# A change to a kernel

A Trainium2 kernel in Tile for eight cores. Each change is traced through the code before it is run; then its result is given, and at the end why.

## The inputs

From the reference program:

~~~python
kernel_name = 'mk_seq_postln_d2_jaxref_r8_e1020f'
~~~

The reference program's inputs, by name, type and shape, before any split over the cores:

~~~text
L0_attn_x: bfloat16 [16, 512, 128]
L0_attn_k1: bfloat16 [16, 128]
L0_attn_k2: bfloat16 [16, 128]
L0_attn_k3: bfloat16 [16, 128]
L0_attn_a1: bfloat16 [16, 64, 1]
L0_attn_a2: bfloat16 [16, 64, 1]
L0_attn_b1: bfloat16 [16, 64, 1]
L0_attn_b2: bfloat16 [16, 64, 1]
L0_attn_c: bfloat16 [16, 64, 1]
L0_attn_value_weight: bfloat16 [16, 128, 64]
L0_attn_output_weight: bfloat16 [16, 128, 64]
L0_ffn_Wr: bfloat16 [128, 8]
L0_ffn_br: bfloat16 [8]
L0_ffn_W1: bfloat16 [8, 128, 256]
L0_ffn_b1: bfloat16 [8, 256]
L0_ffn_W2: bfloat16 [8, 256, 128]
L0_ffn_b2: bfloat16 [8, 128]
L1_attn_Wqkv: bfloat16 [384, 128]
L1_attn_Wout: bfloat16 [128, 128]
L1_attn_Wpos: bfloat16 [16, 4]
L1_attn_coeffs: bfloat16 [4, 101]
L1_ffn_gate_w: bfloat16 [8, 128]
L1_ffn_shared_gate: bfloat16 [256, 128]
L1_ffn_shared_up: bfloat16 [256, 128]
L1_ffn_shared_down: bfloat16 [128, 256]
L1_ffn_r_gate: bfloat16 [8, 256, 128]
L1_ffn_r_up: bfloat16 [8, 256, 128]
L1_ffn_r_down: bfloat16 [8, 128, 256]
~~~

## The kernel

This version passes the check below.

~~~python
import numpy as np
import concourse.bass as bass
from concourse import mybir
BF = mybir.dt.bfloat16
FH = mybir.dt.float16
F32 = mybir.dt.float32
ACT = mybir.ActivationFunctionType
OP = mybir.AluOpType
AX = mybir.AxisListType
def input_shard_spec():
    c8 = ("core_a", "core_b", "hbm")
    return {
        "L0_attn_x": (c8, None, None),
        "L0_attn_a1": (c8, None, None),
        "L0_attn_a2": (c8, None, None),
        "L0_attn_b1": (c8, None, None),
        "L0_attn_b2": (c8, None, None),
        "L0_attn_c": (c8, None, None),
    }
def _pos_matrix():
    proto = np.linspace(0.0, 1.0, 64).astype(np.float32)
    d = np.abs(np.arange(-511, 513))
    d[-1] = 511
    rel = d.astype(np.float32) / np.float32(511)
    idx = np.clip(np.round(rel * np.float32(63)).astype(np.int64), 0, 63)
    m = np.zeros((64, 1024), np.float32)
    for t in range(64):
        k = idx - t
        m[t] = np.where(k >= 0, proto[np.maximum(k, 0)], 0.0)
    return m.astype(np.float16)
def kernel(tc, ins, outs):
    nc = tc.nc
    out = outs[0]
    V, S, G, T, Q = nc.vector, nc.scalar, nc.gpsimd, nc.tensor, nc.sync
    with (
        tc.manual_schedule(engines={mybir.EngineType.SP}),
        tc.sbuf_pool(name="cst", bufs=1) as cst,
        tc.sbuf_pool(name="wrk", bufs=2) as wrk,
        tc.psum_pool(name="ps", bufs=2) as ps,
        tc.tile_pool(name="dr", bufs=1, space=bass.MemoryType.DRAM) as drp,
    ):
        def const(shape, dt, name):
            return cst.tile(shape, dt, name=name, tag=name)
        def work(shape, dt, name, bufs=2):
            return wrk.tile(shape, dt, name=name, tag=name, bufs=bufs)
        def pw(shape, dt, name):
            return ps.tile(shape, dt, name=name, tag="w", bufs=2)
        def pq(shape, dt, name):
            return ps.tile(shape, dt, name=name, tag="qk", bufs=2)
        def py(shape, dt, name):
            return ps.tile(shape, dt, name=name, tag="y", bufs=1)
        def pv(shape, dt, name):
            return ps.tile(shape, dt, name=name, tag="pv", bufs=1)
        class Stream:
            def __init__(self, name, big, y):
                self.n, self.big, self.y = name, big, y
                self.p = pq if big else pw
            def w(self, shape, dt, name, bufs=1):
                return wrk.tile(shape, dt, name=name, tag=name + self.n, bufs=bufs)
        ident = const([128, 128], BF, "ident")
        G.memset(ident[:], 1.0)
        G.affine_select(out=ident[:], in_=ident[:], pattern=[[-1, 128]], compare_op=OP.is_equal, fill=0.0, base=0, channel_multiplier=1)
        iotf = wrk.tile([128, 512], F32, name="iotf", tag="th", bufs=2)
        G.iota(iotf[:], [[1, 512]], base=0, channel_multiplier=0, allow_small_or_imprecise_dtypes=True)
        tri = const([128, 512], BF, "tri")
        G.memset(tri[:], 1.0)
        G.affine_select(out=tri[:], in_=tri[:], pattern=[[1, 512]], compare_op=OP.is_ge, fill=0.0, base=0, channel_multiplier=-1)
        identh = const([128, 128], FH, "identh")
        V.tensor_copy(identh[:], ident[:])
        ones1 = const([128, 128], BF, "ones1")
        V.memset(ones1[:], 1.0)
        iw = const([128, 4, 8], F32, "iw")
        G.iota(iw[:], [[0, 4], [-1, 8]], base=8, channel_multiplier=0, allow_small_or_imprecise_dtypes=True)
        pcol = const([128, 1], F32, "pcol")
        G.iota(pcol[:], [[0, 1]], base=8, channel_multiplier=-1, allow_small_or_imprecise_dtypes=True)
        mhalf = const([128, 4], F32, "mhalf")
        V.memset(mhalf[:], -0.5)
        rm = const([128, 16], F32, "rm")
        V.tensor_reduce(rm[:], ident[:].rearrange("p (h d) -> p h d", h=16), AX.X, OP.add)
        xin = ins["L0_attn_x"]
        xb = [const([128, 4, 128], BF, f"x{b}") for b in range(2)]
        sraw = const([5, 128], BF, "sraw")
        for i, n in enumerate(("a1", "b1", "a2", "b2", "c")):
            Q.dma_start(out=sraw[i : i + 1, :], in_=ins["L0_attn_" + n].rearrange("h p o -> o (h p)"))
        Q.dma_start(out=xb[0][:], in_=xin[0].rearrange("(t p) w -> p t w", p=128))
        kraw = const([48, 128], BF, "kraw")
        for i in range(3):
            S.dma_start(out=kraw[16 * i : 16 * i + 16, :], in_=ins[f"L0_attn_k{i + 1}"][:, :])
        warm = const([128, 1], F32, "warm")
        V.memset(warm[:], 0.0)
        S.activation(warm[:], warm[:], ACT.Sin)
        vw = const([128, 16, 64], BF, "vw")
        Q.dma_start(out=vw[:], in_=ins["L0_attn_value_weight"].rearrange("h w a -> w h a"))
        Q.dma_start(out=xb[1][:], in_=xin[1].rearrange("(t p) w -> p t w", p=128))
        owr = wrk.tile([128, 16, 64], BF, name="owr", tag="sl", bufs=2)
        Q.dma_start(out=owr[:], in_=ins["L0_attn_output_weight"].rearrange("h w a -> w h a"))
        cf = const([4, 64], BF, "cf")
        G.dma_start(out=cf[:], in_=ins["L1_attn_coeffs"][:, 0:64])
        wpT = const([4, 16], BF, "wpT")
        G.dma_start(out=wpT[:], in_=ins["L1_attn_Wpos"].rearrange("h f -> f h"), allow_slow_non_contiguous=True)
        posm = nc.inline_tensor(_pos_matrix())
        pm = wrk.tile([64, 1024], FH, name="pm", tag="th", bufs=2)
        G.dma_start(out=pm[:], in_=posm[:, :])
        wr = const([128, 8], BF, "wr")
        G.dma_start(out=wr[:], in_=ins["L0_ffn_Wr"][:, :])
        br = const([1, 8], BF, "br")
        G.dma_start(out=br[:], in_=ins["L0_ffn_br"][None, :])
        b1p = const([128, 256], BF, "b1p")
        V.memset(b1p[:], 0.0)
        b1r = b1p[0:8]
        G.dma_start(out=b1r, in_=ins["L0_ffn_b1"][:, :])
        b2 = const([128, 128], BF, "b2")
        V.memset(b2[:], 0.0)
        G.dma_start(out=b2[0:8, :], in_=ins["L0_ffn_b2"][:, :])
        w1 = const([128, 8, 128, 2], BF, "w1")
        w2 = const([128, 8, 2, 128], BF, "w2")
        wqr = const([128, 3, 128], BF, "wqr")
        wor = const([128, 128], BF, "wor")
        gwr = const([8, 128], BF, "gwr")
        graw = const([128, 9, 2, 128], BF, "graw")
        uraw = const([128, 9, 2, 128], BF, "uraw")
        draw = const([128, 9, 128, 2], BF, "draw")
        def load_w():
            Q.dma_start(out=w1[:], in_=ins["L0_ffn_W1"].rearrange("e d (p c) -> d e p c", c=2))
            Q.dma_start(out=w2[:], in_=ins["L0_ffn_W2"].rearrange("e (p c) d -> p e c d", c=2))
            Q.dma_start(out=wqr[:], in_=ins["L1_attn_Wqkv"].rearrange("(k p) d -> p k d", p=128))
            Q.dma_start(out=wor[:], in_=ins["L1_attn_Wout"][:, :])
            Q.dma_start(out=gwr[:], in_=ins["L1_ffn_gate_w"][:, :])
        def load_ffn1():
            Q.dma_start(out=graw[:, 0:8], in_=ins["L1_ffn_r_gate"].rearrange("e (p c) h -> p e c h", c=2))
            Q.dma_start(out=graw[:, 8], in_=ins["L1_ffn_shared_gate"].rearrange("(p c) h -> p c h", c=2))
            Q.dma_start(out=uraw[:, 0:8], in_=ins["L1_ffn_r_up"].rearrange("e (p c) h -> p e c h", c=2))
            Q.dma_start(out=uraw[:, 8], in_=ins["L1_ffn_shared_up"].rearrange("(p c) h -> p c h", c=2))
            Q.dma_start(out=draw[:, 0:8], in_=ins["L1_ffn_r_down"].rearrange("e h (p c) -> h e p c", c=2))
            Q.dma_start(out=draw[:, 8], in_=ins["L1_ffn_shared_down"].rearrange("h (p c) -> h p c", c=2))
        def evac(dst, src, eng):
            if eng is S:
                S.copy(dst, src)
            else:
                eng.tensor_copy(dst, src)
        def transposes(dst, srcs, ncol, eng=V, scale=None):
            n = len(srcs)
            for i in range(0, n, 4):
                m = min(4, n - i)
                p = pw([128, 4, ncol], BF, "tps")
                for j in range(m):
                    T.transpose(p[:, j, :], srcs[i + j], ident[0:ncol, 0:ncol])
                if scale is not None:
                    S.activation(dst[:, i : i + m, :], p[:, 0:m, :], ACT.Copy, scale=scale)
                else:
                    evac(dst[:, i : i + m, :], p[:, 0:m, :], eng)
                yield
        kT = const([128, 48], BF, "kT")
        for _ in transposes(kT[:].rearrange("p (o k) -> p o k", o=1), [kraw[:]], 48):
            pass
        owT = const([128, 8, 128], BF, "owT")
        def prep_ow():
            v = wrk.tile([128, 64, 16], BF, name="owp", tag="sl", bufs=2)
            G.tensor_copy(v[:], owr[:].rearrange("w h a -> w a h"))
            yield from transposes(owT, [v[:, 8 * k : 8 * k + 8, :].rearrange("p a h -> p (a h)") for k in range(8)], 128, S)
        eb = const([128, 16, 896], BF, "eb")
        fdr = drp.tile([16, 1024], BF, name="fdr")
        def prep_pos():
            wps = pw([64, 16], F32, "wps")
            T.matmul(wps[:], lhsT=cf[:], rhs=wpT[:], start=True, stop=True)
            wc = const([64, 16], FH, "wc")
            V.tensor_copy(wc[:], wps[:])
            zb = const([16, 1], F32, "zb")
            V.tensor_scalar(zb[:], sinv[1][0:16, 0:1], 0.0, None, OP.mult)
            fsb = wrk.tile([16, 1024], BF, name="fsb", tag="hr", bufs=1)
            for i in range(2):
                fps = pw([16, 512], F32, "fps")
                T.matmul(fps[:], lhsT=wc[:], rhs=pm[:, 512 * i : 512 * i + 512], start=True, stop=True)
                S.activation(fsb[:, 512 * i : 512 * i + 512], fps[:], ACT.Exp, bias=zb[:])
            Q.dma_start(out=fdr[:], in_=fsb[:])
        def load_eb():
            for h in range(16):
                a = fdr[h, 0:1023]
                src = bass.AP(a.tensor, a.offset, [[1, 128], [1, 896]])
                Q.dma_start(out=eb[:, h, :], in_=src)
        wT = const([128, 4, 128], BF, "wT")
        gwT = const([128, 8], BF, "gwT")
        def prep_attn1():
            p = pw([128, 4, 128], BF, "tps")
            for j in range(3):
                T.transpose(p[:, j, :], wqr[:, j, :], ident[:])
            T.transpose(p[:, 3, :], wor[:], ident[:])
            S.copy(wT[:], p[:])
            p2 = pw([128, 8], BF, "gwp")
            T.transpose(p2[:], gwr[:], ident[0:8, 0:8])
            S.copy(gwT[:], p2[:])
            yield
        gT = const([128, 18, 128], BF, "gT")
        uT = const([128, 18, 128], BF, "uT")
        dT = const([128, 18, 128], BF, "dT")
        def prep_ffn1():
            yield from transposes(gT, [graw[:, i // 2, i % 2, :] for i in range(18)], 128, S)
            yield from transposes(uT, [uraw[:, i // 2, i % 2, :] for i in range(18)], 128, S)
            yield from transposes(dT, [draw[:, i // 2, :, i % 2] for i in range(18)], 128, scale=0.5)
        def layernorm(c, s, o, nt, eng):
            st = c.w([128, 4, 6], F32, "st")
            mv = c.w([128, 4, 2], F32, "mv")
            rs = c.w([128, 4], F32, "rs")
            nm = c.w([128, 4], F32, "nm")
            for t in range(nt):
                V.bn_stats(st[:, t, :], s[:, t, :])
            for t in range(nt):
                V.bn_aggr(mv[:, t, :], st[:, t, :])
            ve = c.w([128, 4], F32, "ve")
            V.tensor_scalar(ve[:, 0:nt], mv[:, 0:nt, 1], 1e-5, None, OP.add)
            G.tensor_tensor(rs[:, 0:nt], ve[:, 0:nt], mhalf[:, 0:nt], OP.pow)
            if S in eng:
                V.scalar_tensor_tensor(nm[:, 0:nt], mv[:, 0:nt, 0], -1.0, rs[:, 0:nt], OP.mult, OP.mult)
            for t in range(nt):
                e = eng[t % len(eng)]
                if e is S:
                    S.activation(o[:, t, :], s[:, t, :], ACT.Identity, scale=rs[:, t : t + 1], bias=nm[:, t : t + 1])
                else:
                    e.tensor_scalar(o[:, t, :], s[:, t, :], mv[:, t, 0:1], rs[:, t : t + 1], OP.subtract, OP.mult)
        def transpose_x(c, dst, src, idn, dt, nt=4, eng=V):
            p = c.p([128, 4, 128], dt, "xtp")
            for t in range(nt):
                T.transpose(p[:, t, :], src[:, t, :], idn[:])
            evac(dst[:, 0 : 128 * nt].rearrange("p (t n) -> p t n", t=nt), p[:, 0:nt, :], eng)
        def xt_tile(c, name, dt):
            return wrk.tile([128, 512], dt, name=name, tag="xT" + c.n, bufs=2)
        vst = [wrk.tile([128, 4, 64, 16], BF, name=f"vs{b}", tag=("xm", "qz")[b], bufs=(1, 3)[b]) for b in range(2)]
        vs = [[vst[b][:, t] for t in range(4)] for b in range(2)]
        x0T = [const([128, 512], BF, f"x0T{b}") for b in range(2)]
        x2T = [const([128, 512], FH, f"x2T{b}") for b in range(2)]
        zs = [const([128, 4, 48], F32, f"zs{b}") for b in range(2)]
        def l0x(c, b):
            xT = x0T[b]
            transpose_x(c, xT, xb[b], ident, BF, eng=V if b == 0 else S)
            yield
            z = c.p([128, 4, 48], F32, "z")
            for t in range(4):
                T.matmul(z[:, t, :], lhsT=xT[:, 128 * t : 128 * t + 128], rhs=kT[:], start=True, stop=True)
            V.tensor_copy(zs[b][:, :, 0:16], z[:, :, 0:16])
            V.tensor_scalar(zs[b][:, :, 16:48], z[:, :, 16:48], 20.0, -20.0, OP.min, OP.max)
            yield
        def l0v(c, b):
            xT = x0T[b]
            nh = 16 if c.big else 8
            for t in range(4):
                for h0 in range(0, 16, nh):
                    p = c.p([128, nh, 64], F32, "vp")
                    for h in range(h0, h0 + nh, 8):
                        T.matmul(p[:, h - h0 : h - h0 + 8, :], lhsT=xT[:, 128 * t : 128 * t + 128], rhs=vw[:, h : h + 8, :], start=True, stop=True)
                    evac(vs[b][t][:, :, h0 : h0 + nh], p[:].rearrange("p h a -> p a h"), V if (t % 2 and b == 0) else S)
                    yield
        def l0b(c, b, x1):
            z = zs[b]
            if b == 0:
                V.tensor_copy(p1[:], gv[:, 0])
                V.tensor_scalar(p2c[:], gv[:, 1], 20.0, -20.0, OP.min, OP.max)
            zc = work([128, 2, 4, 16], F32, "zc")
            V.tensor_tensor(zc[:, 0], z[:, :, 0:16], p1[:].rearrange("p t r h -> p t (r h)"), OP.add)
            V.tensor_scalar(zc[:, 0], zc[:, 0], 20.0, -20.0, OP.min, OP.max)
            V.tensor_tensor(zc[:, 1], z[:, :, 16:32], z[:, :, 32:48], OP.subtract)
            V.tensor_tensor(zc[:, 1], zc[:, 1], p2c[:].rearrange("p t r h -> p t (r h)"), OP.subtract)
            cr = work([128, 2, 4, 16], BF, "cr")
            S.activation(cr[:], zc[:], ACT.Exp)
            yield
            den = c.p([128, 4, 16], F32, "den")
            for t in range(4):
                for u in range(t):
                    T.matmul(den[:, t, :], lhsT=ones1[:], rhs=cr[:, 0, u, :], start=(u == 0), stop=False)
                T.matmul(den[:, t, :], lhsT=tri[:, 0:128], rhs=cr[:, 0, t, :], start=(t == 0), stop=False)
                T.matmul(den[:, t, :], lhsT=ident[:], rhs=cr[:, 1, t, :], start=False, stop=True)
            cva = wrk.tile([128, 4, 64, 16], BF, name="cv", tag="every", bufs=1) if b == 0 else None
            cv, rv = [], []
            for t in range(4):
                c1 = cva[:, t] if b == 0 else wrk.tile([128, 64, 16], BF, name=f"cv{t}", tag="pr", bufs=6)[:]
                r1 = vs[b][t]
                V.tensor_tensor(c1, vs[b][t], cr[:, 0, t : t + 1, :].to_broadcast([128, 64, 16]), OP.mult)
                re = G if (b == 1 and t % 2 == 1) else V
                re.tensor_tensor(r1, vs[b][t], cr[:, 1, t : t + 1, :].to_broadcast([128, 64, 16]), OP.mult)
                cv.append(c1)
                rv.append(r1)
                if t == 0:
                    rd = work([128, 4, 16], F32, "rd")
                    V.reciprocal(rd[:], den[:])
                    rh = work([128, 4, 16], BF, "rh")
                    V.tensor_copy(rh[:], rd[:])
                    rdr = work([128, 2, 4, 8, 16], BF, "rdr")
                    V.tensor_copy(rdr[:, 0], rh[:].unsqueeze(2).to_broadcast([128, 4, 8, 16]))
                    V.tensor_tensor(rdr[:, 1], rd[:].unsqueeze(2).to_broadcast([128, 4, 8, 16]), rh[:].unsqueeze(2).to_broadcast([128, 4, 8, 16]), OP.subtract)
                    rdp = c.p([128, 512], F32, "rdp")
                    for u in range(4):
                        for j in range(2):
                            T.matmul(rdp[:, 128 * u : 128 * u + 128], lhsT=rdr[:, j, u].rearrange("p a h -> p (a h)"), rhs=ident[:], start=(j == 0), stop=(j == 1))
                    rden = work([128, 512], F32, "rden")
                    S.copy(rden[:], rdp[:])
                yield
            y = c.y([128, 4, 128], F32, "y0")
            for t in range(4):
                T.matmul(y[:, t, :], lhsT=x0T[b][:, 128 * t : 128 * t + 128], rhs=ident[:], start=(t == 0), stop=False, skip_group_check=True)
            nk = 2 if c.big else 1
            for k in range(0, 8, nk):
                p = c.p([128, nk, 512], F32, "cum")
                for j in range(nk):
                    for t in range(4):
                        T.matmul(p[:, j, 128 * t : 512], lhsT=cv[t][:, 8 * (k + j) : 8 * (k + j) + 8, :], rhs=tri[:, 0 : 512 - 128 * t],
                                 start=(t == 0), stop=False, skip_group_check=True)
                    for t in range(4):
                        T.matmul(p[:, j, 128 * t : 128 * t + 128], lhsT=rv[t][:, 8 * (k + j) : 8 * (k + j) + 8, :], rhs=ident[:],
                                 start=False, stop=(t == 3), skip_group_check=True)
                o = work([128, 2, 512], BF, "o0", bufs=3)
                V.tensor_tensor(o[:, 0:nk], p[:, 0:nk], rden[:].unsqueeze(1).to_broadcast([128, nk, 512]), OP.mult)
                for j in range(nk):
                    for t in range(4):
                        T.matmul(y[:, t, :], lhsT=o[:, j, 128 * t : 128 * t + 128], rhs=owT[:, k + j, :],
                                 start=False, stop=(k + j == 7), skip_group_check=True)
                yield
            layernorm(c, y, x1, 4, [V] if b == 0 else [S])
            yield
        def argmax8(c, l, nt):
            mx = c.w([128, 4], F32, "mx")
            V.tensor_reduce(mx[:, 0:nt], l[:, 0:nt, :], AX.X, OP.max)
            eq = c.w([128, 4, 8], F32, "eq")
            V.tensor_tensor(eq[:, 0:nt], l[:, 0:nt], mx[:, 0:nt].unsqueeze(2).to_broadcast([128, nt, 8]), OP.is_equal)
            V.tensor_tensor(eq[:, 0:nt], eq[:, 0:nt], iw[:, 0:nt], OP.mult)
            m2 = c.w([128, 4], FH, "m2")
            V.tensor_reduce(m2[:, 0:nt], eq[:, 0:nt], AX.X, OP.max)
            return mx, m2
        def bcast_T(c, col, nt, name):
            p = c.p([128, 512], F32, name)
            for t in range(nt):
                T.matmul(p[:, 128 * t : 128 * t + 128], lhsT=col[:, t : t + 1].to_broadcast([128, 128]), rhs=identh[:], start=True, stop=True)
            return p
        def ffn0(c, b, x1, x2, ln):
            xT = xt_tile(c, "x1T", FH)
            transpose_x(c, xT, x1, identh, FH)
            l = c.p([128, 4, 8], F32, "l0")
            for t in range(4):
                T.matmul(l[:, t, :], lhsT=xT[:, 128 * t : 128 * t + 128], rhs=wr[:], start=True, stop=False)
                T.matmul(l[:, t, :], lhsT=ones1[0:1, :], rhs=br[:], start=False, stop=True)
            mx, m2 = argmax8(c, l, 4)
            d = c.w([128, 4, 8], F32, "ld")
            V.tensor_tensor(d[:], l[:], mx[:].unsqueeze(2).to_broadcast([128, 4, 8]), OP.subtract)
            S.activation(d[:], d[:], ACT.Exp)
            yield
            ip = bcast_T(c, m2, 4, "idp")
            idx = work([128, 512], FH, "idx")
            V.tensor_copy(idx[:], ip[:])
            yield
            m = wrk.tile([128, 8, 512], FH, name="msk", tag="msk", bufs=1)
            xm = wrk.tile([128, 8, 512], FH, name="xm", tag="xm", bufs=1)
            for e in (6, 7, 0, 1, 2, 3, 4, 5):
                V.tensor_scalar(m[:, e, :], idx[:], float(8 - e), None, OP.is_equal)
                (G if e > 5 else V).tensor_tensor(xm[:, e, :], xT[:], m[:, e, :], OP.mult)
                if e % 4 == 1:
                    yield
            ohT = work([128, 512], BF, "ohT", bufs=1)
            V.tensor_scalar(ohT[:], idx[:], pcol[:], None, OP.is_equal)
            mp = c.w([128, 4], F32, "mp")
            V.tensor_reduce(mp[:], d[:], AX.X, OP.add)
            V.reciprocal(mp[:], mp[:])
            yield
            h = work([128, 2, 512], BF, "h0", bufs=1)
            pc = [c.p([128, 512], F32, "hp") for _ in range(2)]
            for e in (0, 1, 2, 3, 4, 5, 6, 7):
                for i in range(2):
                    T.matmul(pc[i][:], lhsT=w1[:, e, :, i], rhs=xm[:, e, :], start=(e == 0), stop=False)
                if e % 2:
                    yield
            for i in range(2):
                T.matmul(pc[i][:], lhsT=b1p[:].rearrange("k (p c) -> k p c", c=2)[:, :, i], rhs=ohT[:], start=False, stop=True)
                if i == 0 and c.big:
                    S.activation(h[:, i, :], pc[i][:], ACT.Relu)
                else:
                    V.tensor_scalar(h[:, i, :], pc[i][:], 0.0, None, OP.max)
            yield
            y = c.y([128, 4, 128], F32, "y1")
            for t in range(4):
                T.matmul(y[:, t, :], lhsT=ohT[:, 128 * t : 128 * t + 128], rhs=b2[:], start=(t == 0), stop=False, skip_group_check=True)
            for e in (0, 1, 2, 6, 3, 4, 5, 7):
                hm = work([128, 2, 512], BF, "hmg" if e > 5 else "hm", bufs=2)
                (G if e > 5 else V).tensor_tensor(hm[:], h[:], m[:, e : e + 1, :].to_broadcast([128, 2, 512]), OP.mult)
                for i in range(2):
                    for t in range(4):
                        T.matmul(y[:, t, :], lhsT=hm[:, i, 128 * t : 128 * t + 128], rhs=w2[:, e, i, :],
                                 start=False, stop=(e == 7 and i == 1), skip_group_check=True)
                yield
            s = work([128, 4, 128], F32, "s", bufs=1)
            for t in range(4):
                V.scalar_tensor_tensor(s[:, t, :], y[:, t, :], mp[:, t : t + 1], x1[:, t, :], OP.mult, OP.add)
            layernorm(c, s, x2, 4, ln)
            yield
        def qkv(c, b, x2, res, e1):
            xT = x2T[b]
            transpose_x(c, xT, x2, identh, FH, eng=e1)
            xR = xt_tile(c, "x2R", FH)
            V.tensor_copy(xR[:].rearrange("p (t n) -> p t n", t=4), xT[:].rearrange("p (t n) -> p t n", t=4)[:, :, ::-1])
            qT = work([128, 512], BF, "qT")
            kT_ = work([128, 512], BF, "kT_")
            qz = [work([128, 16, 256], BF, "qz", bufs=3) for _ in range(2)]
            va = work([128, 4, 16, 9], BF, "va")
            G.memset(va[:, :, :, 8:9], 1.0)
            yield
            p = c.p([128, 512], F32, "qp")
            T.matmul(p[:], lhsT=wT[:, 0, :], rhs=xT[:], start=True, stop=True)
            evac(qT[:], p[:], V)
            p = c.p([128, 512], F32, "qp")
            T.matmul(p[:], lhsT=wT[:, 1, :], rhs=xR[:], start=True, stop=True)
            evac(kT_[:], p[:], e1)
            yield
            for h in range(16):
                for qh in range(2):
                    (G if h % 4 == 3 else V).tensor_scalar(qz[qh][:, h, :], qT[:, 256 * qh : 256 * qh + 256], rm[:, h : h + 1], None, OP.mult)
                if h % 8 == 7:
                    yield
            p = c.p([128, 4, 128], F32, "vp1")
            for t in range(4):
                T.matmul(p[:, t, :], lhsT=xR[:, 128 * t : 128 * t + 128], rhs=wT[:, 2, :], start=True, stop=True)
            evac(va[:, :, :, 0:8], p[:].rearrange("p t (h d) -> p t h d", h=16), e1)
            res.extend((qz, kT_, va))
            yield
        SC = float(8.0 ** -0.5)
        cnt = [0]
        def attn(b, r, o1):
            qz, kT_, va = r
            for qh in range(2):
                acc = pv([128, 2, 16, 9], F32, "acc")
                first = True
                for gp in range(2):
                    for k in range(2):
                        h0 = 8 * gp + 4 * k
                        for jt in range(4):
                            s = pq([128, 4, 256], F32, "sc")
                            for i in (0, 2):
                                T.matmul(s[:, i : i + 2, :], lhsT=kT_[:, 128 * jt : 128 * jt + 128],
                                         rhs=qz[qh][:, h0 + i : h0 + i + 2, :], start=True, stop=True)
                            pr = work([128, 4, 256], BF, "pr", bufs=6)
                            S.activation(pr[:], s[:], ACT.Exp, scale=SC)
                            off = 384 - 128 * jt + 256 * qh
                            ebv = eb[:, h0 : h0 + 4, off : off + 256]
                            eng = G if cnt[0] % 4 == 3 else V
                            cnt[0] += 1
                            prv = pr[:]
                            eng.tensor_tensor(prv, prv, ebv, OP.mult)
                            for i in range(4):
                                for it in range(2):
                                    T.matmul(acc[:, it, h0 + i, :], lhsT=pr[:, i, 128 * it : 128 * it + 128], rhs=va[:, jt, h0 + i, :],
                                             start=first, stop=(jt == 3), skip_group_check=True)
                                    first = False
                            yield
                rc = work([128, 2, 16], F32, "rc")
                V.reciprocal(rc[:], acc[:, :, :, 8])
                V.tensor_tensor(o1[:, 2 * qh : 2 * qh + 2, :].rearrange("p t (h d) -> p t h d", h=16), acc[:, :, :, 0:8],
                                rc[:].unsqueeze(3).to_broadcast([128, 2, 16, 8]), OP.mult)
        def proj(c, b, o1, x3, t0, nt, eng):
            oT = xt_tile(c, "oT", BF)
            transpose_x(c, oT, o1[:, t0 : t0 + nt], ident, BF, nt)
            p = c.y([128, 4, 128], F32, "yp")
            for t in range(nt):
                T.matmul(p[:, t, :], lhsT=oT[:, 128 * t : 128 * t + 128], rhs=wT[:, 3, :], start=True, stop=False)
                T.matmul(p[:, t, :], lhsT=x2T[b][:, 128 * (t0 + t) : 128 * (t0 + t) + 128], rhs=identh[:], start=False, stop=True)
            layernorm(c, p, x3[:, t0 : t0 + nt], nt, eng)
            yield
        def ffn1(c, x3, fin, t0, nt, eng):
            n = 128 * nt
            x3v = x3[:, t0 : t0 + nt]
            xT = xt_tile(c, "x3T", FH)
            transpose_x(c, xT, x3v, identh, FH, nt)
            l = c.p([128, 4, 8], F32, "l1")
            for t in range(nt):
                T.matmul(l[:, t, :], lhsT=xT[:, 128 * t : 128 * t + 128], rhs=gwT[:], start=True, stop=True)
            mx, m2 = argmax8(c, l, nt)
            sg = c.w([128, 4], F32, "sg")
            S.activation(sg[:, 0:nt], mx[:, 0:nt], ACT.Tanh, scale=0.5)
            sgh = c.w([128, 4], FH, "sgh")
            V.tensor_scalar(sgh[:, 0:nt], sg[:, 0:nt], 0.5, 0.5, OP.mult, OP.add)
            yield
            ip = bcast_T(c, m2, nt, "idp")
            idx = work([128, 512], FH, "idx")
            V.tensor_copy(idx[:, 0:n], ip[:, 0:n])
            sp = bcast_T(c, sgh, nt, "scp")
            xsT = xt_tile(c, "xsT", FH)
            V.tensor_tensor(xsT[:, 0:n], xT[:, 0:n], sp[:, 0:n], OP.mult)
            m = wrk.tile([128, 8, 512], FH, name="msk", tag="msk", bufs=1)
            xm = wrk.tile([128, 8, 512], FH, name="xm", tag="xm", bufs=1)
            yield
            y = c.y([128, 4, 128], F32, "y2")
            for t in range(nt):
                T.matmul(y[:, t, :], lhsT=xT[:, 128 * t : 128 * t + 128], rhs=identh[:], start=(t == 0), stop=False, skip_group_check=True)
            def swiglu(ci, pairs, h):
                gp = c.p([128, 512], F32, "gp")
                up = c.p([128, 512], F32, "up")
                for i, (e, xx) in enumerate(pairs):
                    st, sp_ = i == 0, i == len(pairs) - 1
                    T.matmul(gp[:, 0:n], lhsT=gT[:, 2 * e + ci, :], rhs=xx, start=st, stop=sp_)
                    T.matmul(up[:, 0:n], lhsT=uT[:, 2 * e + ci, :], rhs=xx, start=st, stop=sp_)
                th = work([128, 512], F32, "th")
                S.activation(th[:, 0:n], gp[:, 0:n], ACT.Tanh, scale=0.5)
                sl = work([128, 512], F32, "sl")
                V.scalar_tensor_tensor(sl[:, 0:n], th[:, 0:n], 1.0, gp[:, 0:n], OP.add, OP.mult)
                V.tensor_tensor(h[:, ci, 0:n], sl[:, 0:n], up[:, 0:n], OP.mult)
            hs = work([128, 2, 512], BF, "h0", bufs=1)
            for ci in range(2):
                swiglu(ci, [(8, xT[:, 0:n])], hs)
                for e in range(4 * ci, 4 * ci + 4):
                    V.tensor_scalar(m[:, e, 0:n], idx[:, 0:n], float(8 - e), None, OP.is_equal)
                    (G if e % 4 == 3 else V).tensor_tensor(xm[:, e, 0:n], xsT[:, 0:n], m[:, e, 0:n], OP.mult)
                yield
            for ci in range(2):
                for t in range(nt):
                    T.matmul(y[:, t, :], lhsT=hs[:, ci, 128 * t : 128 * t + 128], rhs=dT[:, 16 + ci, :],
                             start=False, stop=False, skip_group_check=True)
            hr = work([128, 2, 512], BF, "hr", bufs=1)
            for ci in range(2):
                swiglu(ci, [(e, xm[:, e, 0:n]) for e in range(8)], hr)
                yield
            for e in (0, 1, 2, 6, 3, 4, 5, 7):
                hm = work([128, 2, 512], BF, "hmg" if e > 5 else "hm", bufs=2)
                (G if e > 5 and nt == 4 else V).tensor_tensor(hm[:, :, 0:n], hr[:, :, 0:n], m[:, e : e + 1, 0:n].to_broadcast([128, 2, n]), OP.mult)
                for ci in range(2):
                    for t in range(nt):
                        T.matmul(y[:, t, :], lhsT=hm[:, ci, 128 * t : 128 * t + 128], rhs=dT[:, 2 * e + ci, :],
                                 start=False, stop=(e == 7 and ci == 1), skip_group_check=True)
                yield
            layernorm(c, y, fin, nt, eng)
            yield
        def send(b, fin, t0, nt):
            ev_ = wrk.tile([128, 8, 512], BF, name="every", tag="every", bufs=1)[:, :, 0 : 128 * nt]
            with tc.collective(replica_groups=[list(range(8))], shared_outs=[ev_[:]], sems=1) as cc:
                (recv,) = cc.sems
                cc.remote_dma_broadcast_einops(ev_[:], fin[:, 0:nt].rearrange("p t w -> p (t w)"), remote_sem=recv, repeat="R p f -> S p R f")
                cc.wait_inc(recv, 16, acquire=[ev_[:]])
            o = out.rearrange("(r b) (t p) w -> b t p r w", b=2, p=128)[b]
            e = ev_[:].rearrange("p r (t w) -> t p r w", t=nt)
            for t in range(nt):
                (Q if t % 2 == 0 else S).dma_start(out=o[t0 + t], in_=e[t])
        def drive(main, side, k, drain=True):
            for _ in main:
                for _ in range(k):
                    next(side, None)
            if drain:
                for _ in side:
                    pass
        def run(g):
            for _ in g:
                pass
        def chain(*gs):
            for g in gs:
                yield from g
        x1 = [const([128, 4, 128], FH, f"x1_{b}") for b in range(2)]
        x2 = [const([128, 4, 128], FH, f"x2_{b}") for b in range(2)]
        x3 = [const([128, 4, 128], FH, f"x3_{b}") for b in range(2)]
        o1 = [const([128, 4, 128], BF, f"o1_{b}") for b in range(2)]
        fin = [const([128, 4, 128], BF, f"fin{i}") for i in range(3)]
        A = Stream("a", True, py)
        B = Stream("b", False, pv)
        C = Stream("b", False, py)
        def tail(c, b, f, t0, nt, e1, e2):
            yield from proj(c, b, o1[b], x3[b], t0, nt, e1)
            yield from ffn1(c, x3[b], fin[f], t0, nt, e2)
            send(b, fin[f], t0, nt)
        run(l0x(A, 0))
        MAGIC = 12582912.0
        TWOPI = 2 * np.pi
        abp = pq([128, 5], BF, "abp")
        T.transpose(abp[:], sraw[:], ident[0:5, 0:5])
        abf = const([128, 5], F32, "abf")
        V.tensor_scalar(abf[:, 0:4:2], abp[:, 0:4:2], float(1.0 / (511.0 * TWOPI)), None, OP.mult)
        V.tensor_scalar(abf[:, 1:4:2], abp[:, 1:4:2], float(1.0 / TWOPI), None, OP.mult)
        cblk = const([128, 2], FH, "cblk")
        V.memset(cblk[:], 0.0)
        sinv = []
        for f in range(2):
            sarg = wrk.tile([128, 512], F32, name="sarg", tag="pr", bufs=6)
            skk = wrk.tile([128, 512], F32, name="skk", tag="pr", bufs=6)
            sv = wrk.tile([128, 512], FH, name="sinv", tag="o0", bufs=3)
            V.tensor_scalar(sarg[:], iotf[:], abf[:, 2 * f : 2 * f + 1], abf[:, 2 * f + 1 : 2 * f + 2], OP.mult, OP.add)
            V.tensor_scalar(skk[:], sarg[:], MAGIC, None, OP.add)
            V.scalar_tensor_tensor(skk[:], skk[:], MAGIC, sarg[:], OP.subtract, OP.subtract)
            S.activation(sv[:], skk[:], ACT.Sin, scale=float(-TWOPI))
            sinv.append(sv)
        V.tensor_copy(cblk[0:64, 0:1], abp[0:64, 4:5])
        V.tensor_copy(cblk[64:128, 1:2], abp[64:128, 4:5])
        pps = pq([128, 4, 2, 2], F32, "pps")
        for f in range(2):
            for t in range(4):
                T.matmul(pps[:, t, f, :], lhsT=sinv[f][:, t * 128 : t * 128 + 128], rhs=cblk[:], start=True, stop=True)
        mine = const([128, 16], F32, "mine")
        V.tensor_copy(mine[:], pps[:].rearrange("p t f h -> p (t f h)"))
        gat = const([128, 8, 16], F32, "gat")
        with tc.collective(replica_groups=[list(range(8))], shared_outs=[gat[:]], sems=1) as cc:
            (recv,) = cc.sems
            cc.remote_dma_broadcast_einops(gat[:], mine[:], remote_sem=recv, repeat="R p f -> S p R f")
            cc.wait_inc(recv, 16, acquire=[gat[:]])
        gv = gat[:].rearrange("p r (t f h) -> p f t r h", t=4, f=2)
        p1 = const([128, 4, 8, 2], F32, "p1")
        p2c = const([128, 4, 8, 2], F32, "p2c")
        r0, r1 = [], []
        run(l0x(B, 1))
        run(l0v(A, 0))
        prep_pos()
        load_w()
        load_ffn1()
        load_eb()
        run(prep_ow())
        run(l0v(B, 1))
        run(prep_attn1())
        side = chain(l0b(B, 1, x1[1]), prep_ffn1())
        drive(l0b(A, 0, x1[0]), side, 1, False)
        drive(ffn0(A, 0, x1[0], x2[0], [V]), side, 1, False)
        drive(qkv(A, 0, x2[0], r0, S), side, 1, False)
        drive(attn(0, r0, o1[0]), chain(side, ffn0(C, 1, x1[1], x2[1], [V]), qkv(C, 1, x2[1], r1, V)), 1)
        side = tail(C, 0, 0, 0, 4, [V], [V])
        side2 = tail(C, 1, 1, 0, 2, [V], [V])
        for n, _ in enumerate(attn(1, r1, o1[1])):
            if n < 16:
                next(side, None)
            elif n == 16:
                run(side)
            else:
                next(side2, None)
        run(side2)
        run(tail(A, 1, 2, 2, 2, [V], [V]))
~~~

## The check

Each version is built for the chip and then run in the instruction-level simulator with its race detector on. The run must end, and the outputs must be finite and agree with the reference within bounds. A version can fail by a data race, a semaphore race, a deadlock, NaN or inf, wrong values, a read of memory that it has not written, or a refusal by the build. The simulator fills memory that was never written with NaN and refuses most reads of bytes that still belong to an earlier tile. Tile gives a tile its slot at its first write; tiles of one tag take their slots in the order in which the code first writes them, while other ready work may be reordered; a deadlock over slots is found when the kernel is built.

## Change 1, to the kernel above

~~~diff
--- before.py
+++ after.py
@@ -549,7 +549,7 @@
         x2 = [const([128, 4, 128], FH, f"x2_{b}") for b in range(2)]
         x3 = [const([128, 4, 128], FH, f"x3_{b}") for b in range(2)]
         o1 = [const([128, 4, 128], BF, f"o1_{b}") for b in range(2)]
-        fin = [const([128, 4, 128], BF, f"fin{i}") for i in range(3)]
+        fin = [const([128, 4, 128], BF, f"fin{i}") for i in range(4)]
         A = Stream("a", True, py)
         B = Stream("b", False, pv)
         C = Stream("b", False, py)
@@ -607,15 +607,17 @@
         drive(l0b(A, 0, x1[0]), side, 1, False)
         drive(ffn0(A, 0, x1[0], x2[0], [V]), side, 1, False)
         drive(qkv(A, 0, x2[0], r0, S), side, 1, False)
-        drive(attn(0, r0, o1[0]), chain(side, ffn0(C, 1, x1[1], x2[1], [V]), qkv(C, 1, x2[1], r1, V)), 1)
-        side = tail(C, 0, 0, 0, 4, [V], [V])
-        side2 = tail(C, 1, 1, 0, 2, [V], [V])
+        side = chain(side, ffn0(C, 1, x1[1], x2[1], [V]), qkv(C, 1, x2[1], r1, V), tail(C, 0, 0, 0, 2, [V], [V]))
+        for n, _ in enumerate(attn(0, r0, o1[0])):
+            next(side, None)
+            if n % 4 == 3:
+                next(side, None)
+        while not r1:
+            next(side)
+        side = chain(side, tail(C, 0, 1, 2, 2, [V], [V]), tail(C, 1, 2, 0, 2, [V], [V]))
         for n, _ in enumerate(attn(1, r1, o1[1])):
-            if n < 16:
+            next(side, None)
+            if n % 2 == 1:
                 next(side, None)
-            elif n == 16:
-                run(side)
-            else:
-                next(side2, None)
-        run(side2)
-        run(tail(A, 1, 2, 2, 2, [V], [V]))
+        run(side)
+        run(tail(A, 1, 3, 2, 2, [V], [V]))
~~~

### Trace

1. The diff, hunk by hunk.
 - `fin` grows from 3 to 4 const tiles of [128, 4, 128] BF, which adds 1 KiB per partition under its own tag.
 - The drive of `attn(0, ...)` becomes a loop. It takes one side step per trip, and a second when `n % 4 == 3`. The side chain gains `tail(C, 0, 0, 0, 2, ...)`.
 - `while not r1: next(side)` is new.
 - A second chain is built from the rest of the old one, `tail(C, 0, 1, 2, 2)` and `tail(C, 1, 2, 0, 2)`. It gets one step per trip of `attn(1, ...)`, and a second when `n % 2 == 1`.
 - `run(side)` and `tail(A, 1, 3, 2, 2)` end the kernel. The buffers concerned include `o1`, `x3`, `fin`, tags `msk`, `xm`, `h0`, `hr`, `every`, `xTb`, and PSUM tags `w`, `y`, `qk`, `pv`.

2. `fin` indices. The tails use `fin[0]`, `fin[1]`, `fin[2]`, `fin[3]`, each once. `layernorm(c, y, fin, nt, eng)` writes t = 0, 1, and `send` reads `fin[:, 0:nt]` with nt = 2, so only written columns are read. Output tiles: core b = 0 gets t0 = 0 and 2, b = 1 gets t0 = 0 and 2, so all eight are covered. This closes.

3. Is the old `side` empty when it enters the new chain?
 - `l0b` for B (not big, nk = 1) yields 1 + 4 + 8 + 1 = 14 times. `prep_ffn1` transposes 18 sources in groups of 4, so 5 yields, three times over: 15. The total is 29.
 - The drives call it once per main yield: `l0b(A)` 1 + 4 + 4 + 1 = 10.
 - `ffn0` yields 1 + 1 + 2 (e = 1 and 5) + 1 + 4 + 1 + 8 + 1 = 19.
 - `qkv` yields 1 + 1 + 2 + 1 = 5. That makes 34 calls, more than 29.
 The old side is exhausted, `gT`, `uT`, `dT` are written, and the new chain starts directly in `ffn0(C, 1, ...)`.

4. First loop, trip counts. `attn` yields 2 × 2 × 2 × 4 = 32 times, so n = 0..31. After trip n, the side calls number n + 1 + floor((n + 1)/4), and 40 after n = 31. `ffn0` takes calls 1 to 19 and `qkv` calls 20 to 24. Call 25 opens `tail(C, 0, 0, 0, 2)`. At n = 18 the count is 23; at n = 19 it reaches 25.

5. Does that tail read `o1[0][:, 0:2]` too early? `proj` runs `transpose_x(c, oT, o1[:, t0 : t0 + nt], ident, BF, nt)`. In `attn` the writer is `V.tensor_tensor(o1[:, 2 * qh : 2 * qh + 2, :]...`, which stands after the sixteen yields of one `qh`. For qh = 0 it is emitted between the yields n = 15 and n = 16. Call 25 is at n = 19, so the write precedes the read, and Tile orders the pair.

6. Slots of `qz` (three). `vst[1]` took one and the A `qkv` took two. The C `qkv` writes its tiles from call 22, at n = 17. Its second tile needs the slot of A's `qz[0]`, whose last reads are the `qh = 0` matmuls, emitted by n = 15. The first needs `vst[1]`, last read in `l0b(B)`, which is complete. No cycle arises here.

7. `while not r1`. `res.extend((qz, kT_, va))` runs within call 24, so `r1` is full and the loop body never runs.

8. Where the first tail stands afterwards. `proj` yields 1 time. `ffn1` yields 1 + 1 + 2 + 2 + 8 + 1 = 15. So a tail is 16 yields, followed by `send` without a yield. Calls 25 to 40 are exactly those 16; `send(0, fin[0], 0, 2)` is still outstanding.

9. Second loop, first trips. Call 1, at n = 0, resumes the old chain, emits that send, and moves on into `tail(C, 0, 1, 2, 2)`. It reads `o1[0][:, 2:4]`. The first `for` ran `attn(0)` to exhaustion, so the qh = 1 write has been emitted. This read is good. The tail takes calls 1 to 16.

10. Second loop, middle trip. Calls after trip n are n + 1 + floor((n + 1)/2).
 - n = 9: 10 + 5 = 15.
 - n = 10: 11 + 5 = 16, the last yield of the second tail.
 - n = 11: call 17 emits `send(0, fin[1], 2, 2)` and runs straight on into `tail(C, 1, 2, 0, 2)`.
 Is `o1[1][:, 0:2]` written by then? That tail's `proj` emits `T.transpose(p[:, t, :], src[:, t, :], idn[:])` with src = `o1[1][:, 0:2]`, t = 0, 1. `attn(1)` writes those columns between the yields n = 15 and n = 16, and n = 11 is before it.

11. Is there any earlier writer of `o1[1]`? `o1 = [const(...)]` only makes the tile. The single writer under that name is the `attn` line for b = 1, reached through `attn(1, r1, o1[1])`. No memset touches it, and its tag `o1_1` has one tile. So when the transpose is emitted, nothing has written its operand. Dependencies follow emission order, so the later `V.tensor_tensor` is ordered behind this read at most as a write after a read. It cannot supply the value.

12. Could a miscount save it? The read would be legal only at n = 16 or later. By the end of n = 15 there are 24 calls, so the third tail would have to open at call 25 or later, eight further yields than the count in steps 8 to 10 gives. The removed code held its own side to tail 0 for n < 16 and first stepped `side2` at n = 17; the new loop has no such gate. The order is fixed by Python, on every schedule.

13. Remaining places. `tail(A, 1, 3, 2, 2)` runs after `attn(1)` has ended, so `o1[1][:, 2:4]` is written. The tag `every` has one slot; each send writes it, waits with `acquire`, and stores it before the next send is emitted. With nt = 2, the `hmg` products move to VectorE, a legal elementwise op on SBUF. PSUM tags keep 2 + 4 + 1 + 1 = 8 banks, as in the Trainium skill's PSUM page of eight 2 KiB banks per partition. None of these adds a fault.

14. Weighing. One certain fault was found: at trip n = 11 of the second attention, TensorE transposes `o1[1][:, 0:2]` four trips before the only line that writes it is emitted. Tile gives a slot at first write, and the operand has no written bytes at that point. It might surface as a builder complaint about a tile without a slot, or as NaN filtering through, but the first thing met is the read of memory that was never written. The forecast is a failure of that kind.

Verdict before the run: it reads memory that it has not written, or goes out of bounds (chance of passing: 3 in 100).

### Result

The version produced NaN or inf.

~~~text
concourse.bass_interp.WorkerFailure: Worker process crashed during simulation: 1 (exit code 1), 2 (exit code 1), 3 (exit code 1), 4 (exit code 1), 5 (exit code 1), 6 (exit code 1), 7 (exit code 1), 8 (exit code 1)
Worker 1 raised bass_rust.NonfiniteError: xtp_2381 has 32768 nan elements, 100%
(The other workers' errors are in this exception's `raised`, and on stderr.)
~~~

## Trying a fix

Steps 10 and 11 found it: at n = 11 `tail(C, 1, 2, 0, 2)` transposes the unwritten `o1[1][:, 0:2]`. The message's `xtp_2381` is such a `transpose_x` output: 128 partitions × 2 × 128 columns = 32768 NaN elements, 100%. The third tail must open at n = 16 or later.

~~~diff
--- before.py
+++ after.py
@@ -618,5 +618,5 @@
         for n, _ in enumerate(attn(1, r1, o1[1])):
             next(side, None)
-            if n % 2 == 1:
+            if n > 16 and n % 2 == 1:
                 next(side, None)
         run(side)
~~~

With one side step per trip through n = 16, calls 1 to 16 finish the second tail at n = 15. Call 17, at n = 16, emits its send and opens the third tail just after `attn` has written `o1[1][:, 0:2]`. The margin is zero trips, but Python fixes the count. Later odd trips keep the second step. The remaining risk is a slot deadlock in the patched order, or a race among the four sends that the NaN hid; tags and bank totals are unchanged. Chance of passing: 88 in 100.

The patched version passed the check.

The run confirms that opening the third tail at n = 16 removes the NaN and that the four sends pass together; the patched version was not run on a chip. The patch cures the fault: the write of `o1[1][:, 0:2]` is now emitted before its read. It gives up the second side step on the eight odd trips through n = 15. The order still rests on a yield count with no trip to spare, so an explicit gate in `tail` would be another place to mend.

## Why change 1 failed

Dependencies follow emission order, so a reader emitted before its tile's only writer gets no value from it; `const` alone writes nothing. Here Python's count of side calls sets that order. Before the change `side2` was a generator of its own, first stepped at n = 17, after the write for qh = 0.

On a chip (not run) the code shows harm: the projection would read whatever SBUF held, and two output tiles of b = 1 would be wrong.

The trace in hindsight. The forecast was right about the cause: step 10 decided it, and steps 11 and 12 closed off an earlier writer and a miscount. Recounted, the 29 yields and 34 calls of step 3, the 40 of step 4, the 16 yields of step 8 and the 24 calls of step 12 all hold, and the patched version, which rests on the counts of steps 3, 4 and 8, passed. Step 2's "core b = 0" misnames b: in `"(r b) (t p) w -> b t p r w"` the core is r, and b is one of its two sequences; the cover of eight tiles stands.

Step 14's "the first thing met is the read of memory that was never written" is not how it surfaced. The read was let through, and the NaN was reported in the transposed tile, an outcome the step had listed only as possible. The result also settles its doubt about "a builder complaint about a tile without a slot": the build finished and the simulation ran.

To carry over. When a change re-paces interleaved generators, count the calls to find the trip at which each consumer is first stepped, and compare it with the trip at which its producer's write is emitted.
